# A change to a kernel

A Trainium2 kernel in raw Bass. Each change is traced through the code before it is run; then its result is given, and at the end why.

## The inputs

From the reference program:

~~~python
kernel_name = 'mk_metaformer_d1_conv_nchw256_0f2dba'
_drawn_inputs = setup_inputs
def setup_inputs(seed: int = 0):
    np.random.seed(seed)
    _w = jnp.asarray
    def _rec_inputs():
        import jax
        import jax.numpy as jnp
        _gk = jax.random.key(seed)
        x = -0.0009896 + 1 * jax.random.normal(jax.random.fold_in(_gk, 1), (2, 256, 56, 56), jnp.float32)
        return x
    x = _rec_inputs()
    def _L0_conv_setup():
        import jax, jax.numpy as jnp
        import numpy as np
        K = 7
        NH = 8
        def _window_start(L, k):
            i = jnp.arange(L)
            return jnp.clip(i - k // 2, 0, L - k)
        key = jax.random.key(seed)
        ks = jax.random.split(key, 5)
        B, C, H, W = (2, 256, 56, 56)
        return {'x': jax.random.normal(ks[0], (B, C, H, W), dtype=jnp.float32), 'w_qkv': jax.random.normal(ks[1], (3 * C, C), dtype=jnp.float32) * 0.02, 'b_qkv': jnp.zeros((3 * C,), dtype=jnp.float32), 'rpb': jax.random.normal(ks[2], (NH, 2 * K - 1, 2 * K - 1), dtype=jnp.float32) * 0.02, 'w_proj': jax.random.normal(ks[3], (C, C), dtype=jnp.float32) * 0.02, 'b_proj': jnp.zeros((C,), dtype=jnp.float32)}
    _L0_conv_all = _L0_conv_setup()
    _L0_conv_in = {k: v for k, v in _L0_conv_all.items() if k in ('w_qkv', 'b_qkv', 'rpb', 'w_proj', 'b_proj', )}
    del _L0_conv_all
    def _L0_ffn_setup():
        import jax, jax.numpy as jnp
        import numpy as np
        TOP_K = 2
        key = jax.random.key(seed)
        ks = jax.random.split(key, 4)
        B, L, D, H, E = (8, 4096, 256, 1024, 8)
        s = 0.02
        return {'x': jax.random.normal(ks[0], (B, L, D), jnp.float32), 'Wg': jax.random.normal(ks[1], (D, E), jnp.float32) * s, 'bg': jnp.zeros((E,), jnp.float32), 'W1': jax.random.normal(ks[2], (E, D, H), jnp.float32) * s, 'b1': jnp.zeros((E, H), jnp.float32), 'W2': jax.random.normal(ks[3], (E, H, D), jnp.float32) * s, 'b2': jnp.zeros((E, D), jnp.float32)}
    _L0_ffn_all = _L0_ffn_setup()
    _L0_ffn_in = {k: v for k, v in _L0_ffn_all.items() if k in ('Wg', 'bg', 'W1', 'b1', 'W2', 'b2', )}
    del _L0_ffn_all
    return {
        "x": x,
        "L0_conv_w_qkv": _L0_conv_in["w_qkv"],
        "L0_conv_b_qkv": _L0_conv_in["b_qkv"],
        "L0_conv_rpb": _L0_conv_in["rpb"],
        "L0_conv_w_proj": _L0_conv_in["w_proj"],
        "L0_conv_b_proj": _L0_conv_in["b_proj"],
        "L0_ffn_Wg": _L0_ffn_in["Wg"],
        "L0_ffn_bg": _L0_ffn_in["bg"],
        "L0_ffn_W1": _L0_ffn_in["W1"],
        "L0_ffn_b1": _L0_ffn_in["b1"],
        "L0_ffn_W2": _L0_ffn_in["W2"],
        "L0_ffn_b2": _L0_ffn_in["b2"],
    }
def setup_inputs(seed=0):
    import zlib
    import numpy as np
    out = dict(_drawn_inputs(seed))
    spreads = {'L0_conv_b_qkv': (0.0, 0.1),
     'L0_conv_b_proj': (0.0, 0.1),
     'L0_ffn_bg': (0.0, 0.1),
     'L0_ffn_b1': (0.0, 0.307),
     'L0_ffn_b2': (0.0, 0.1)}
    factors = {'L0_conv_w_qkv': 3.096, 'L0_conv_rpb': 28.237}
    for name, (base, spread) in spreads.items():
        noise = np.random.default_rng([zlib.crc32(name.encode()), seed]).standard_normal(out[name].shape)
        drawn = base * np.exp(spread * noise) if base else spread * noise
        out[name] = jnp.asarray(drawn.astype(out[name].dtype))
    for name, factor in factors.items():
        out[name] = (out[name] * factor).astype(out[name].dtype)
    return out
~~~

## The kernel

This version passes the check below. Parts that the changes do not touch are left out, as marked.

~~~python
import concourse.bass as bass
from concourse import mybir
from contextlib import ExitStack
F32 = mybir.dt.float32
F16 = mybir.dt.float16
BF16 = mybir.dt.bfloat16
I32 = mybir.dt.int32
U32 = mybir.dt.uint32
ALU = mybir.AluOpType
ACT = mybir.ActivationFunctionType
AX = mybir.AxisListType
B, C, H, W = 2, 256, 56, 56
TOKENS = B * H * W
KC = C // 128
NH, HD, WIN = 8, 32, 7
HALF = WIN // 2
QR, QC = 8, 8
TQ = QR * QC
QT = 112
HP = NH // 2
VW = 4 * HD + 2
VROW = HP * VW
KR, KCOL = QR + WIN - 1, QC + WIN - 1
KEYS = KR * KCOL
BANDS = H // QR
COLS = W // QC
BAND = QR * W
# ... lines 28 to 35 stand in the diff
PAD_R, PAD_C = BIAS_R + QR - 1, BIAS_C + QC - 1
RPB = 2 * WIN - 1
E, FH = 8, 1024
HC = FH // 128
ST = 256
CHOICES = 2 * TOKENS
NT = (CHOICES + E * (ST - 1)) // ST
SLOTS = NT * ST
CAP = TOKENS + ST
# ... lines 45 to 48 left out
WSCALE = 64.0
EW = KC * FH
WCH = EW // 2
MAXT = (TOKENS + ST - 1) // ST
BLK = 2 * TPG
def row_offset(r):
    return 0 if r == 0 else (-2 * HALF if r == BANDS - 1 else -HALF)
def key_col(t):
    return min(max(QC * t - HALF, 0), W - KCOL)
def split_on_act(act, w_in, hi):
    act.activation(hi, w_in, ACT.Copy, scale=WSCALE)
    return act.activation(w_in, w_in, ACT.Copy, scale=WSCALE)
def stage_a(nc, x, wqkv, bqk, bv, rpb, w1, ident, rpb_pad, rpb_cols, qk_hi, qk_lo, v_rows, bias, w1s):
    with ExitStack() as c:
        def sb(name, shape, dt):
            return c.enter_context(nc.sbuf_tensor(name, shape, dt))
        def sem(name):
            return c.enter_context(nc.semaphore(name))
# ... lines 67 to 84 left out
        v_sb = sb("a_v", [QT, 2, TPG * HP, VW], F16)
# ... lines 86 to 121 left out
        def by_row(t2):
            return t2.rearrange("p (r t w) -> p r t w", r=QR, t=COLS)
        def by_tile(buf, s, m):
            return buf[:, s, m, :].rearrange("p (r w t) -> p r t w", r=QR, t=COLS) if m < 2 else by_row(buf[:, s, m, :])
        def w1_part(n, e, s):
            return w1s[:, bass.ds(e, 1), n, s * WCH:(s + 1) * WCH].rearrange("p a n -> p (a n)")
        with nc.Block() as block:
            @block.sync
            def _(sp):
                def load(s, tok):
                    sp.dma_start(xg[:, s], x[bass.ds(tok, BAND), :].rearrange("(t p) c -> p t c", p=QT)
                                 ).then_inc(x_in[s], 16)
                def load_w1(s, e):
                    sp.dma_start(w1_in[:, s], w1[:, bass.ds(e, 1), s * WCH:(s + 1) * WCH
                                                 ].rearrange("p a n -> p (a n)")).then_inc(w1_ld[s], 16)
                def step(s, tok, e, left):
# ... lines 138 to 145 left out
                    sp.dma_start(qk_hi[:, :, bass.ds(tok, BAND)], o_hi[:, s]).then_inc(stored_hi[s], 16)
                    sp.dma_start(qk_lo[:, :, bass.ds(tok, BAND)], o_lo[:, s]).then_inc(stored_lo[s], 16)
                    sp.wait_ge(v_out, s + 1)
                    sp.dma_start(v_rows[bass.ds(tok, BAND), :].rearrange("(t p) c -> p t c", p=QT),
                                 v_sb[:, s].rearrange("p (t h) d -> p t (h d)", t=TPG)).then_inc(stored_v[s], 16)
                load(0, 0)
                sp.dma_start(id_a[:, :], ident).then_inc(ident_in, 16)
# ... lines 153 to 177 left out
            def _(dve):
# ... lines 179 to 193 left out
                def scale(s):
# ... lines 195 to 207 left out
                def step(s, last):
# ... lines 209 to 212 left out
                    for m in range(4):
                        dve.wait_ge(qh_ok, m + 1)
                        b = b_qk[:, m:m + 1]
                        if m < 2:
                            for t in range(COLS):
                                low = dve.scalar_tensor_tensor(
# ... lines 219 to 221 left out
                                    ALU.add, ALU.subtract)
                        else:
                            low = dve.scalar_tensor_tensor(o_lo[:, s, m, :], ps_q[:, m, 0:BAND], b, o_hi[:, s, m, :],
                                                           ALU.add, ALU.subtract)
                        if m == 0 and not last:
                            scale(1 - s)
# ... lines 228 to 235 left out
                    for t in range(0, TPG, 2):
                        dve.wait_ge(v_ok, t // 2 + 1)
                        add = dve.tensor_tensor(v_f[:, s, t:t + 2, :],
                                                ps_v[0:QT, t // 2, :].rearrange("p (t c) -> p t c", t=2),
                                                b_v[:, :].rearrange("p (a c) -> p a c", a=1).to_broadcast([QT, 2, C]),
                                                ALU.add)
                        add.then_inc(vf_ok if t else v_read, 1)
# ... lines 243 to 247 left out
                scale(0)
# ... lines 249 to 262 left out
            def _(act):
# ... lines 264 to 266 left out
                def roots(s):
                    act.wait_ge(var_ok, 1)
                    act.sem_inc(var_ok, -1)
                    act.activation(sd[:, s, :], st2[:, s, :, 1], ACT.Sqrt, bias=eps[:, :]).then_inc(sd_ok, 1)
# ... lines 271 to 278 left out
                def step(s, e, last):
# ... lines 280 to 283 left out
                    for m in range(4):
                        act.wait_ge(q_ok, m + 1)
                        act.activation(by_tile(o_hi, s, m), by_row(ps_q[:, m, 0:BAND]), ACT.Identity,
                                       bias=b_qk[:, m:m + 1]).then_inc(qh_ok, 1)
# ... lines 288 to 295 left out
                    act.copy(v_sb[:, s, :, 0:2 * HD], v_f[:, s].rearrange("p t (h d) -> p (t h) d", h=HP)
# ... lines 297 to 311 left out
            def _(pool):
                def split_w1(s, e, first):
                    pool.wait_ge(w1_hi, 1)
                    pool.sem_inc(w1_hi, -1)
                    for a, b in ((0, 128), (128, WCH)):
                        low = pool.tensor_tensor(w1_part(1, e, s)[:, a:b], w1_in[:, s, a:b], w1_part(0, e, s)[:, a:b],
                                                 ALU.subtract)
                        if a == 0 and not first:
# ... lines 320 to 323 left out
                pool.dma_start(pad[:, QR - 1:QR - 1 + RPB, QC - 1:QC - 1 + RPB], rpb).then_inc(pad_in, 16)
# ... lines 325 to 327 left out
                for j in range(QC):
                    pool.dma_start(rpb_cols[j], rpb_pad[:, :, QC - 1 - j:QC - 1 - j + BIAS_C]).then_inc(pad_in, 16)
                for s in range(2):
                    split_w1(s, 0, True)
                pool.wait_ge(pad_in, 32 + 16 * QC)
                for i in range(QR):
                    for h in range(2):
                        pool.dma_start(bias[h * TQ + i * QC:h * TQ + (i + 1) * QC],
                                       rpb_cols[:, h * HP:(h + 1) * HP, QR - 1 - i:QR - 1 - i + BIAS_R, :]
                                       ).then_inc(pad_in, 16)
                with pool.Fori(0, GROUPS // 2) as i:
                    for s in range(2):
                        pool.wait_ge(vh_ok, 1)
                        pool.sem_inc(vh_ok, -1)
                        pool.tensor_tensor(v_sb[:, s, :, 2 * HD + 2:VW],
                                           v_f[:, s].rearrange("p t (h d) -> p (t h) d", h=HP),
                                           v_sb[:, s, :, 0:2 * HD], ALU.subtract).then_inc(v_out, 1)
                        split_w1(s, i + 1, False)
                pool.wait_ge(pad_in, 32 + 16 * QC + 32 * QR)
            @block.tensor
            def _(pe):
# ... lines 349 to 358 left out
                def step(s, last):
                    pe.wait_ge(xt_ok, 1)
                    pe.sem_inc(xt_ok, -1)
                    for m in range(4):
                        for n in range(3 * KC):
                            (w, xx), k = parts[n % 3], n // 3
                            mm = pe.matmul(ps_q[:, m, 0:BAND], w[:, k, m * 128:(m + 1) * 128], xx[:, s, k, :],
# ... lines 366 to 369 left out
                    for t in range(TPG):
                        if last and t % 2 == 0:
                            pe.wait_ge(v_read, GROUPS - 1 + t // 2)
                        for n in range(3 * KC):
                            (w, xx), k = parts[n % 3], n // 3
                            mm = pe.matmul(ps_v[0:QT, t // 2, (t % 2) * C:(t % 2 + 1) * C],
                                           xx[:, s, k, t * QT:(t + 1) * QT], w[:, k, 2 * C:3 * C],
# ... lines 377 to 386 left out
def stage_b(nc, qk_hi, qk_lo, v_rows, bias, q_mask, k_mask, ident16, attn):
    with ExitStack() as c:
        def sb(name, shape, dt):
            return c.enter_context(nc.sbuf_tensor(name, shape, dt))
        def sem(name):
            return c.enter_context(nc.semaphore(name))
        K2 = 2 * KEYS
        LANES = 2 * TQ
        PVW = 2 * HD + 2
        id_b = sb("b_ident", [128, 128], F16)
        q_st1 = sb("b_q1", [128, 2, HP, 2, BAND], F16)
        q_st2 = sb("b_q2", [96, 2, HP, 2, BAND], F16)
        k_st1 = sb("b_k1", [128, 2, HP, KR * W], F16)
        k_st2 = sb("b_k2", [96, 2, HP, KR * W], F16)
        v_st = sb("b_v", [CK, COLS, 2, VROW], F16)
# ... lines 402 to 407 stand in the diff
        ps_s = c.enter_context(nc.psum_tensor("b_ps_s", [128, 4, 512], F32))
        ps_p = c.enter_context(nc.psum_tensor("b_ps_p", [128, 2, 1024], F16))
        ps_o = c.enter_context(nc.psum_tensor("b_ps_o", [128, 2, 512], F32))
        ident_in = sem("b_ident_in")
        q_mask_in = sem("b_q_mask_in")
# ... lines 413 to 418 stand in the diff
        p_ok = sem("b_p_ok")
        hi_ok = sem("b_hi_ok")
        lo_ok = sem("b_lo_ok")
        t_ok = sem("b_t_ok")
        pt_ok = sem("b_pt_ok")
        o_ok = sem("b_o_ok")
        norm = sem("b_norm")
        scaled = sem("b_scaled")
        o_free = sem("b_o_free")
# ... lines 428 to 434 stand in the diff
        SPS = COLS * SPT
        STEPS = TP * SPT
        CAST_LAG, READ_LAG, T_LAG, EVAC_LAG, V_LAG = 1, 4, 4, 4, 6
        NORM_LAG, FREE_LAG = 8, 9
        def earlier(k, lag, first):
# ... lines 440 to 445 stand in the diff
                sp.dma_start(id_b[:, :], ident16).then_inc(ident_in, 16)
                k_rows = ((k_st1, 0, 0, qk_hi), (k_st1, 32, 0, qk_lo), (k_st1, 64, 1, qk_hi),
                          (k_st1, 96, 1, qk_lo), (k_st2, 0, 0, qk_hi), (k_st2, 32, 1, qk_hi))
                q_rows = ((q_st1, 0, 0, qk_hi), (q_st1, 32, 0, qk_hi), (q_st1, 64, 1, qk_hi),
                          (q_st1, 96, 1, qk_hi), (q_st2, 0, 0, qk_lo), (q_st2, 32, 1, qk_lo))
                def load_k(s, r0, rows):
                    for dst, row, h, src in rows:
                        sp.dma_start(dst[row:row + 32, s, :, :],
                                     src[:, 2 + h, bass.ds(s * H * W + r0 * W, KR * W)].rearrange("(h d) n -> d h n", d=HD)
                                     ).then_inc(band_in[s], 16)
                def load_q(s, r, rows):
                    for dst, row, h, src in rows:
                        sp.dma_start(dst[row:row + 32, s, :, h, :],
                                     src[:, h, bass.ds(s * H * W + r * BAND, BAND)].rearrange("(h d) n -> d h n", d=HD)
                                     ).then_inc(band_in[s], 16)
                def load_mask(s, r):
                    cls = 0 if r == 0 else (2 if r == BANDS - 1 else 1)
                    sp.dma_start(k_st2[64:96, s], k_mask[cls].rearrange("p (a n) -> p a n", a=1
                                                                       ).to_broadcast([32, HP, KR * W])
                                 ).then_inc(band_in[s], 16)
                def load_part(s, r, r0, part):
                    if part in (0, 1):
                        load_k(s, r0, k_rows[3 * part:3 * part + 3])
                    elif part in (2, 3):
                        load_q(s, r, q_rows[3 * part - 6:3 * part - 3])
                    elif isinstance(r, int):
                        load_mask(s, r)
                    else:
# ... lines 474 to 489 stand in the diff
                                load_v(1, t, r0)
                            elif r_next is not None:
                                load_v(0, t, r0_next)
                            if r_next is not None and 1 <= t <= 5:
                                if t == 1:
                                    sp.wait_ge(qk_used, s + 1)
                                load_part(s, r_next, r0_next, t - 1)
                    if r_next is not None:
                        sp.sem_inc(qk_used, -2)
                    sp.sem_inc(o_out, -TP)
                for part in (0, 1, 4):
                    load_part(0, 0, 0, part)
                sp.wait_ge(q_clear, 2)
                for part in (2, 3):
                    load_part(0, 0, 0, part)
                for s in range(2):
                    sp.dma_start(q_st2[64:96, s].rearrange("p a h n -> p (a h) n"),
                                 q_mask.rearrange("p (a n) -> p a n", a=1).to_broadcast([32, 2 * HP, BAND])
                                 ).then_inc(q_mask_in, 16)
                for t in range(COLS):
# ... lines 510 to 512 left out
                pair(0, 0, 1, QR - HALF)
                with sp.Fori(1, BANDS - 2) as r:
                    pair(r, r * QR - HALF, r + 1, (r + 1) * QR - HALF)
                pair(BANDS - 2, (BANDS - 2) * QR - HALF, BANDS - 1, H - KR)
                pair(BANDS - 1, H - KR, None, None)
            @block.tensor
            def _(pe):
# ... lines 520 to 523 left out
                def scores(j):
                    s, t = j // SPS, j // SPT % COLS
                    if j % SPS == 0:
                        pe.wait_ge(band_in[s], 13 * 16)
                        pe.sem_inc(band_in[s], -13 * 16)
                    for u in range(2):
                        hp = 2 * (j % SPT) + u
                        for rows, q, k in ((128, q_st1, k_st1), (96, q_st2, k_st2)):
# ... lines 532 to 538 stand in the diff
                def transposes(j):
                    for u in range(2):
                        for half in range(2):
                            for n in range(2):
                                m = 4 * u + 2 * half + n
                                last = pe.transpose(ps_p[:, j % 2, m * LANES:(m + 1) * LANES],
                                                    p16[:, j % 4, half * K2 + u * KEYS + n * CK:][:, 0:128], id_b[:, :])
                    last.then_inc(t_ok, 1)
                def values(j, signal=None):
                    n = j // SPT
                    t = n % COLS
                    if j % SPT == 0:
                        pe.wait_ge(o_free, 1)
                        pe.sem_inc(o_free, -1)
                        pe.wait_ge(v_in[t], 32)
                        pe.sem_inc(v_in[t], -32)
                    for u in range(2):
                        hp = 2 * (j % SPT) + u
                        terms = [(m, half, part) for m in range(2) for half, part in ((0, 0), (0, 1), (1, 0))]
                        for i, (m, half, part) in enumerate(terms):
                            width = 2 * HD if part else PVW
                            at = hp * VW + part * PVW
                            last = pe.matmul(ps_o[:, n % 2, hp * PVW:hp * PVW + width], pt_sb[:, j % 4, 4 * u + 2 * half + m, :],
                                             v_st[:, t, m, at:at + width], start=i == 0, stop=i == len(terms) - 1)
# ... lines 563 to 566 left out
                def pair(first, last):
                    used = {q: 0 for q in (lo_ok, pt_ok)}
                    def take(q):
                        used[q] += 1
                        pe.wait_ge(q, used[q])
                    for k in range(STEPS + (V_LAG if last else 0)):
                        tr, va = (earlier(k, lag, first) for lag in (T_LAG, V_LAG))
                        if tr is not None and tr < STEPS:
                            take(lo_ok)
                        band_done = scores(k) if k < STEPS else False
                        if va is not None:
                            take(pt_ok)
                        if tr is not None and tr < STEPS:
                            transposes(tr)
                        if va is not None:
                            values(va, qk_used if band_done else None)
                    for q, n in used.items():
                        pe.sem_inc(q, -n)
                pair(True, False)
                with pe.Fori(1, BANDS - 1):
                    pair(False, False)
                pair(False, True)
            @block.vector
# ... lines 590 to 607 stand in the diff
                        dve.wait_ge(q, used[q])
                    def cast(j):
                        used[p_ok] += 2
                        dve.wait_ge(p_ok, used[p_ok])
                        dve.tensor_copy(p16[:, j % 4, 0:K2], s_sb[:, j % 4, :]).then_inc(hi_ok, 1)
                    def heads(n):
                        return ps_o[:, n % 2, 0:HP * PVW].rearrange("p (a d) -> p a d", d=PVW)
                    def invert(n):
                        take(o_ok)
                        dve.reciprocal(inv[:, n % 2, :], heads(n)[:, :, 2 * HD]).then_inc(norm, 1)
                    def normalise(n):
                        dve.wait_ge(stored[n % COLS], 32)
                        dve.sem_inc(stored[n % COLS], -32)
                        take(norm)
                        for h in range(2):
                            lanes = slice(h * TQ, (h + 1) * TQ)
                            done = dve.tensor_tensor(
                                o_sb[lanes, n % COLS], heads(n)[lanes, :, h * HD:(h + 1) * HD],
                                inv[lanes, n % 2, :].rearrange("p (a b) -> p a b", b=1).to_broadcast([TQ, HP, HD]),
                                ALU.mult)
                        done.then_inc(scaled, 1)
                    def release():
                        take(scaled)
                        dve.sem_inc(o_out, 1)
# ... lines 632 to 642 stand in the diff
                        if ca is not None and ca < STEPS:
                            cast(ca)
                        if n is not None:
                            normalise(n)
# ... lines 647 to 656 stand in the diff
            def _(act):
                def exponential(j, u):
                    act.wait_ge(m_ok, 2 * j + u + 1)
                    p = s_sb[:, j % 4, u * KEYS:(u + 1) * KEYS]
                    act.activation(p, p, ACT.Exp, bias=neg_max[:, j % 4, u:u + 1], scale=-1.0).then_inc(p_ok, 1)
                def pair(first, last):
                    used = 0
                    for k in range(STEPS + (EVAC_LAG if last else 0)):
                        if k < STEPS:
                            for u in range(2):
                                exponential(k, u)
                        ev = earlier(k, EVAC_LAG, first)
                        if ev is not None and ev < STEPS:
                            used += 1
                            act.wait_ge(t_ok, used)
                            act.copy(pt_sb[:, ev % 4, :, :].rearrange("p m q -> p (m q)").bitcast(I32),
                                     ps_p[0:CK, ev % 2, :].bitcast(I32)).then_inc(pt_ok, 1)
                    act.sem_inc(m_ok, -2 * STEPS)
                    act.sem_inc(t_ok, -used)
                pair(True, False)
                with act.Fori(1, BANDS - 1):
                    pair(False, False)
                pair(False, True)
# ... lines 680 to 685 stand in the diff
                        j = earlier(k, CAST_LAG, first)
                        if j is not None and j < STEPS:
                            used += 1
                            pool.wait_ge(hi_ok, used)
                            pool.tensor_tensor(p16[:, j % 4, K2:2 * K2], s_sb[:, j % 4, :], p16[:, j % 4, 0:K2],
                                               ALU.subtract).then_inc(lo_ok, 1)
                    pool.sem_inc(hi_ok, -used)
                pair(True, False)
                with pool.Fori(1, BANDS - 1):
                    pair(False, False)
                pair(False, True)
def stage_c(nc, x, attn, wproj, bproj, wg, bg, ident, w2, consts, tri, tok_no, x1_out, slots_dram, spare, carry, w2s):
    with ExitStack() as c:
        def sb(name, shape, dt):
            return c.enter_context(nc.sbuf_tensor(name, shape, dt))
        def sem(name):
            return c.enter_context(nc.semaphore(name))
# ... lines 703 to 716 left out
        at = sb("c_at", [128, KC, BAND], F32)
# ... lines 718 to 780 left out
        def rows(t, tok):
            return t[bass.ds(tok, BAND), :].rearrange("(t p) c -> p t c", p=QT)
        def w2_part(n, e, s):
            return w2s[:, bass.ds(e, 1), n, s * WCH:(s + 1) * WCH].rearrange("p a n -> p (a n)")
        with nc.Block() as block:
            @block.sync
            def _(sp):
                def load(s, tok):
                    sp.dma_start(a_sb[:, s], rows(attn, tok)).then_inc(a_in[s], 16)
                    sp.dma_start(x_sb[:, s], rows(x, tok)).then_inc(x_in[s], 16)
                def load_w2(s, e):
                    sp.dma_start(w_in[:, s], w2[:, bass.ds(e, 1), s * WCH:(s + 1) * WCH
                                                ].rearrange("p a n -> p (a n)")).then_inc(w2_ld[s], 16)
                def step(s, tok, e, last):
                    sp.wait_ge(x1_ok, s + 1)
                    sp.dma_start(rows(x1_out, tok), x1[:, s]).then_inc(st_x1[s], 16)
# ... lines 797 to 802 left out
                for dst, src in ((w_p[:, :, :], wproj), (w_g[:, :, :], wg), (id_c[:, :], ident)):
                    sp.dma_start(dst, src).then_inc(w_ld_c, 16)
                sp.dma_start(b_p[:, :], bproj.to_broadcast([QT, C])).then_inc(bp_in, 16)
                sp.dma_start(b_g[:, :], bg.to_broadcast([QT, E])).then_inc(k_in, 16)
                sp.dma_start(cf[:, :], consts[0:QT, :]).then_inc(k_in, 16)
                sp.dma_start(tok_sb[:, :], tok_no).then_inc(k_in, 16)
                sp.dma_start(tri_sb[:, :, :], tri).then_inc(tri_in, 16)
# ... lines 810 to 814 left out
                sp.dma_start(x1_out[TOKENS:TOKENS + ST, :], x[0:ST, :]).then_inc(spare_in, 16)
# ... lines 816 to 826 left out
            def _(pe):
# ... lines 828 to 839 left out
                def project():
                    pe.wait_ge(a_ev, 1)
                    pe.sem_inc(a_ev, -1)
                    for t in range(TPG):
                        for k in range(KC):
                            last = pe.matmul(ps_p[0:QT, t // 2, (t % 2) * C:(t % 2 + 1) * C],
                                             at[:, k, t * QT:(t + 1) * QT], w_p[:, k, :], start=k == 0, stop=k == KC - 1)
# ... lines 847 to 869 left out
                def step(s, first, last):
# ... lines 871 to 875 left out
                    if not first:
# ... lines 877 to 889 left out
            def _(act):
# ... lines 891 to 895 left out
                def roots(s):
                    act.wait_ge(var_ok, 1)
                    act.sem_inc(var_ok, -1)
                    act.activation(sd[:, s, :], st2[:, s, :, 1], ACT.Sqrt, bias=eps[:, :]).then_inc(sd_ok, 1)
# ... lines 900 to 907 left out
                def step(s, e, last):
                    if not last:
                        take(at[:, :, :], ps_a[:, :, 0:BAND], a_tr, a_ev)
# ... lines 911 to 915 left out
                take(at[:, :, :], ps_a[:, :, 0:BAND], a_tr, a_ev)
# ... lines 917 to 925 left out
            def _(pool):
                pool.wait_ge(bp_in, 16)
                pool.wait_ge(k_in, 48)
                def add_bias(s):
                    pool.wait_ge(x_in[s], 16)
                    pool.sem_inc(x_in[s], -16)
                    pool.tensor_tensor(x_sb[:, s], x_sb[:, s], b_p[:, :].rearrange("p (a c) -> p a c", a=1
                                                                                 ).to_broadcast([QT, TPG, C]), ALU.add
# ... lines 934 to 947 left out
                def send(s):
# ... lines 949 to 952 left out
                    for t in range(TPG):
                        for k in range(2):
                            b = 2 * t + k
                            pool.indirect_dma_start(out=slots_dram, out_offset=bass.IndirectOffsetOnAxis(
                                ap=slot[:, s, b:b + 1], axis=0), in_=xs[:, s, t, :], in_offset=None
                                                    ).then_inc(sent[s], 16)
                def step(s, sends, first, last):
# ... lines 960 to 963 left out
                    if not first:
# ... lines 965 to 980 left out
            def _(dve):
# ... lines 982 to 989 left out
                def residual_and_norm(s):
# ... lines 991 to 996 left out
                    dve.tensor_tensor(x1[:, s].rearrange("p (b t) c -> p b (t c)", b=2), ps_p[0:QT, :, :],
                                      x_sb[:, s].rearrange("p (b t) c -> p b (t c)", b=2), ALU.add).then_inc(stat, 1)
# ... lines 999 to 1038 left out
                def place(s, tile):
# ... lines 1040 to 1052 left out
                    dve.tensor_scalar(den[:, :], ex[:, :], 1.0, None, ALU.add).then_inc(step_ok, 1)
# ... lines 1054 to 1068 left out
                    dve.tensor_tensor(xs_f[:, s, :, TAIL + 1:TAIL + 1 + E], pairs[:, :, 0, :], pairs[:, :, 1, :],
                                      ALU.add).then_inc(row_ok, 1)
# ... lines 1071 to 1100 left out
def tables():
    import numpy as np
    p = np.arange(128)[:, None]
    route = [np.arange(E)[None] + 0 * p, CAP * np.arange(E)[None] + 0 * p, np.e + np.zeros((128, TPG))]
    tiles = [CAP * np.arange(E + 1), np.arange(NT), ST * np.arange(MAXT)]
    tri = np.zeros((QT, 2, QT), np.float32)
# ... lines 1107 to 1111 left out
    return (np.concatenate(route, 1).astype(np.float32), np.concatenate(tiles)[None].astype(np.float32), tri,
            spare, tok_no.astype(np.int32))
C_CONSTS = 2 * E + TPG
T_CONSTS = E + 1 + NT + MAXT
def stage_e(nc, slots_dram, spare, out, w1s, w2s, b1, b2, ident16, tiles, carry):
    with ExitStack() as c:
        def sb(name, shape, dt):
            return c.enter_context(nc.sbuf_tensor(name, shape, dt))
        def sem(name):
            return c.enter_context(nc.semaphore(name))
# ... lines 1122 to 1131 left out
        first = sb("e_first", [1, E + 1], F32)
# ... lines 1133 to 1176 left out
        with nc.Block() as block:
            @block.sync
            def _(sp):
                def load(j, n):
                    row = sp.value_load(row_no[0:1, bass.ds(n, 1)], min_val=0, max_val=ROWS - ST)
                    sp.dma_start(xg[:, j], slots_dram[bass.ds(row, ST), :].rearrange("(h p) c -> p h c", p=128)
                                 ).then_inc(xg_in[j], 16)
                sp.dma_start(tc[:, :], tiles).then_inc(t_in, 16)
# ... lines 1185 to 1189 left out
                for e in range(E // 2):
                    row = sp.value_load(pad_no[0:1, e:e + 1], min_val=0, max_val=ROWS - ST)
                    sp.dma_start(slots_dram[bass.ds(row, ST), :], spare).then_inc(pad_in, 16)
# ... lines 1193 to 1202 left out
            def _(pool):
                def send(j, n):
# ... lines 1205 to 1211 left out
                    for h in range(2):
                        pool.indirect_dma_start(out=out, out_offset=bass.IndirectOffsetOnAxis(
                            ap=xg[:, j, h, TAIL:TAIL + 1], axis=0), in_=y_sb[:, s, h, :], in_offset=None,
                            compute_op=ALU.add).then_inc(y_done, 16)
# ... lines 1216 to 1222 left out
            def _(pe):
# ... lines 1224 to 1232 left out
                def up(m, e, first):
# ... lines 1234 to 1236 left out
                    for hc in range(HC):
                        if not first or hc >= 4:
                            pe.wait_ge(gs_ok, hc - 3 + (0 if first else HC))
                        n = 0
                        for k in range(KC):
                            for w, p in ((0, 0), (0, 1), (1, 0)):
                                a = k * FH + hc * 128
                                mm = pe.matmul(ps_h[:, hc % 4, 0:ST],
                                               w1s[:, bass.ds(e, 1), w, a:a + 128].rearrange("p a n -> p (a n)"),
# ... lines 1246 to 1248 left out
                    if not first:
                        pe.sem_inc(gs_ok, -HC)
                def down(m, e):
                    s = m % 2
                    for h in range(2):
                        n = 0
                        for hc in range(HC):
                            for g, w in ((g_hi, 0), (g_hi, 1), (g_lo, 0)):
                                a = hc * C
                                mm = pe.matmul(ps_y[:, s, h * C:(h + 1) * C], g[:, s, hc, h * 128:(h + 1) * 128],
                                               w2s[:, bass.ds(e, 1), w, a:a + C].rearrange("p a n -> p (a n)"),
# ... lines 1260 to 1262 left out
                def expert(n):
                    return pe.value_load(tile_expert[0:1, bass.ds(n, 1)], min_val=0, max_val=E - 1)
# ... lines 1265 to 1282 left out
            def _(act):
                act.wait_ge(pad_ok, 1)
                for e in range(E // 2, E):
                    row = act.value_load(pad_no[0:1, e:e + 1], min_val=0, max_val=ROWS - ST)
                    act.dma_start(slots_dram[bass.ds(row, ST), :], spare).then_inc(pad_in, 16)
                act.wait_ge(b1_in, 16)
                act.wait_ge(tab_ok, 1)
                with act.Fori(0, NT // 2) as i:
                    for j in range(2):
                        e = act.value_load(tile_expert[0:1, bass.ds(2 * i + j, 1)], min_val=0, max_val=E - 1)
                        for hc in range(HC):
                            act.wait_ge(h_ok, j * HC + hc + 1)
                            act.activation(gf[:, hc % 4, :], ps_h[:, hc % 4, 0:ST], ACT.Gelu,
                                           bias=b1_sb[:, bass.ds(e * HC + hc, 1)], scale=1.0 / WSCALE).then_inc(g_ok, 1)
                    act.sem_inc(h_ok, -2 * HC)
            @block.vector
            def _(dve):
# ... lines 1300 to 1312 left out
                link(dve.tensor_reduce(n_t[:, :], fill[:, :, :], AX.X, ALU.add))
                link(dve.tensor_tensor_scan(n_end[:, 1:E + 1], ones[:, :], n_t[:, :], 0.0, ALU.mult, ALU.add))
                link(dve.scalar_tensor_tensor(first[:, :], n_end[:, :], -float(ST), at_expert, ALU.mult, ALU.add))
# ... lines 1316 to 1318 left out
                link(dve.tensor_reduce(expert_f[:, :], past[:, :, 0:E - 1], AX.X, ALU.add))
                link(dve.tensor_copy(tile_expert[:, :], expert_f[:, :]))
                link(dve.tensor_tensor(jump[:, :], first[:, 1:E + 1], first[:, 0:E], ALU.subtract))
# ... lines 1322 to 1324 left out
                link(dve.tensor_reduce(start[:, :], move[:, :, :], AX.X, ALU.add))
                dve.scalar_tensor_tensor(row_no[:, :], tile_no, float(ST), start[:, :], ALU.mult, ALU.add
# ... lines 1327 to 1343 left out
                def take_y(j, n, begins):
                    s = j % 2
                    e = dve.value_load(tile_expert[0:1, bass.ds(n, 1)], min_val=0, max_val=E - 1)
# ... lines 1347 to 1351 left out
                    dve.scalar_tensor_tensor(y_f[:, s], ps_y[:, s, :].rearrange("p (h c) -> p h c", h=2),
                                             1.0 / WSCALE, b2_sb[:, bass.ds(e, 1), :].to_broadcast([128, 2, C]),
                                             ALU.mult, ALU.add).then_inc(yf_ok, 1)
                    dve.wait_ge(yf_ok, 1)
                    dve.sem_inc(yf_ok, -1)
                    for h in range(2):
                        last = dve.tensor_scalar(y_sb[:, s, h, :], y_f[:, s, h, :],
                                                 xg_f[:, j, h, bass.ds(e + (TAIL + 1), 1)], None, ALU.mult)
# ... lines 1360 to 1378 left out
def col_windows(q):
    s = min(max(q - HALF, 0), W - WIN)
    return s, s + WIN
def masks():
    import numpy as np
    q = np.zeros((32, QR, W), np.float16)
    for i in range(QR):
        q[i, i, :] = 1
    for w in range(W):
        q[QR + w % MODC, :, w] = 1
    k = np.full((3, 32, KR, W), NEG, np.float16)
    for cls, r in enumerate((0, 1, BANDS - 1)):
        r0 = QR * r + row_offset(r)
        for i in range(QR):
            s = min(max(QR * r + i - HALF, 0), H - WIN) - r0
            k[cls, i, s:s + WIN, :] = 0
    for w in range(W):
        a, b = col_windows(w)
        k[:, QR + w % MODC, :, a:b] = 0
    return q.reshape(32, QR, COLS, QC).transpose(0, 1, 3, 2).reshape(32, BAND), k.reshape(3, 32, KR * W)
def program(nc, t, out):
    def scratch(name, shape, dt):
        return nc.dram_tensor(name, shape, dt, kind="Internal").ap()
    qk_hi = scratch("qk_hi", [128, 4, TOKENS], F16)
    qk_lo = scratch("qk_lo", [128, 4, TOKENS], F16)
    v_rows = scratch("v_rows", [TOKENS, VROW], F16)
    rpb_pad = scratch("rpb_pad", [NH, PAD_R, PAD_C], F32)
    rpb_cols = scratch("rpb_cols", [QC, NH, PAD_R, BIAS_C], F32)
    attn = scratch("attn", [TOKENS, C], F32)
    slots = scratch("slots", [ROWS, ROW], I32)
    with ExitStack() as c:
        w1s = c.enter_context(nc.sbuf_tensor("w1s", [128, E, 2, EW], F16))
        with nc.sbuf_tensor("bias", [2 * TQ, HP, BIAS_R, BIAS_C], F32) as bias:
            stage_a(nc, t["x"], t["wqkv"], t["bqk"], t["bv"], t["rpb"], t["w1"], t["ident"], rpb_pad, rpb_cols,
                    qk_hi, qk_lo, v_rows, bias, w1s)
# ... lines 1414 to 1420 stand in the diff
    import ml_dtypes
# ... lines 1422 to 1433 stand in the diff
        "rpb": inputs["L0_conv_rpb"],
        "wproj": inputs["L0_conv_w_proj"].T.reshape(KC, 128, C).transpose(1, 0, 2),
        "bproj": inputs["L0_conv_b_proj"].reshape(1, C),
        "wg": inputs["L0_ffn_Wg"].reshape(KC, 128, E).transpose(1, 0, 2),
        "bg": inputs["L0_ffn_bg"].reshape(1, E),
        "w1": inputs["L0_ffn_W1"].reshape(E, KC, 128, FH).transpose(2, 0, 1, 3).reshape(128, E, EW),
        "b1": inputs["L0_ffn_b1"].reshape(E * HC, 128).T,
        "w2": inputs["L0_ffn_W2"].reshape(E, HC, 128, C).transpose(2, 0, 1, 3).reshape(128, E, EW),
        "b2": inputs["L0_ffn_b2"].reshape(1, E * C),
        "ident": np.eye(128, dtype=np.float32),
        "ident16": np.eye(128, dtype=np.float16),
        "q_mask": q_mask,
        "k_mask": k_mask,
        "route": route,
        "tiles": tiles,
        "tri": tri.astype(ml_dtypes.bfloat16),
        "spare": spare,
        "tok_no": tok_no,
    }
    arrays = {f"in_{n}": np.ascontiguousarray(a) for n, a in arrays.items()}
    nc = bacc.Bacc("TRN2", target_bir_lowering=False, num_devices=1, dynamic_dma_scratch_size=4096)
    t = {n[3:]: nc.dram_tensor(n, a.shape, mybir.dt.from_np(a.dtype), kind="ExternalInput").ap()
         for n, a in arrays.items()}
# ... lines 1457 to 1460 stand in the diff
~~~

## The check

Each version is built for the chip and then run in the instruction-level simulator with its race detector on. The run must end, and the outputs must be finite and agree with the reference within bounds. A version can fail by a data race, a semaphore race, a deadlock, NaN or inf, wrong values, a read of memory that it has not written, or a refusal by the build. The simulator fills memory that was never written with NaN and refuses most reads of bytes that still belong to an earlier tile. The race detector takes semaphore waits and drains, with what follows from them, as order. Queue order serves between TensorE's matmuls and transposes, except in the row-tile case below; on another engine it does not order a compute instruction's write after an earlier compute instruction's read, whatever the distance. It also counts as data races, when nothing orders them, two engines on one PSUM bank and 32-partition quadrant, reads included; two matmuls from different row tiles of one tiling mode into one bank and quadrant; and two Pool instructions in which different Q7 cores both read or both write the same 16 partitions, the cores being counted from each operand's start partition. A wait on an engine's compute instruction covers its earlier compute instructions. Most reads of SBUF or PSUM bytes last written under another tensor's name are refused, padding included.

## Change 1, to the kernel above

~~~diff
--- before.py
+++ after.py
@@ -28,8 +28,8 @@
 GROUPS = TOKENS // BAND
 TPG = BAND // QT
 TILES = TOKENS // QT
-KC_ROWS = KR // 2
-CK = KC_ROWS * KCOL
+HCOL = KCOL // 2
+CK = KR * HCOL
 MODC = 24
 NEG = -30000.0
 BIAS_R, BIAS_C = KR + HALF * 2, KCOL + HALF * 2
@@ -402,6 +402,7 @@
         s_sb = sb("b_s", [LANES, 4, K2], F32)
         p16 = sb("b_p16", [LANES, 4, 2 * K2 + 32], F16)
         pt_sb = sb("b_pt", [CK, 4, 8, LANES], F16)
+        table = sb("b_table", [LANES, 3, 3, HP, KEYS], F32)
         neg_max = sb("b_neg_max", [LANES, 4, 2], F32)
         inv = sb("b_inv", [LANES, 2, HP], F32)
         o_sb = sb("b_o", [LANES, COLS, HP, HD], F32)
@@ -413,6 +414,7 @@
         band_in = [sem(f"b_band_in{i}") for i in range(2)]
         v_in = [sem(f"b_v_in{i}") for i in range(COLS)]
         clear = sem("b_clear")
+        table_ok = sem("b_table_ok")
         q_clear = sem("b_q_clear")
         s_ok = sem("b_s_ok")
         m_ok = sem("b_m_ok")
@@ -428,7 +430,7 @@
         o_out = sem("b_o_out")
         qk_used = sem("b_qk_used")
         stored = [sem(f"b_stored{i}") for i in range(COLS)]
-        grid = attn.rearrange("(b h w) c -> b h w c", b=B, h=H)
+        tiles = attn.rearrange("(b n q) c -> b n q c", b=B, q=TQ)
         v_grid = v_rows.rearrange("(b h w) c -> b h w c", b=B, h=H)
         TP = 2 * COLS
         SPT = HP // 2
@@ -440,6 +442,15 @@
             return k - lag if k >= lag else (None if first else k - lag + STEPS)
         def tile_of(j):
             return j // SPT if j is not None and j < STEPS and j % SPT == 0 else None
+        def spread_bias(engine, r_cls):
+            y = row_offset((0, 1, BANDS - 1)[r_cls]) + WIN - 1
+            for t_cls, t in enumerate((0, 1, COLS - 1)):
+                xx = key_col(t) - t * QC + WIN - 1
+                for hp in range(HP):
+                    last = engine.tensor_copy(
+                        table[:, r_cls, t_cls, hp, :].rearrange("p (a r w) -> p a r w", a=2, r=KR),
+                        bias[:, hp, y:y + KR, xx:xx + KCOL].rearrange("p r (a w) -> p a r w", a=2))
+            return last
         with nc.Block() as block:
             @block.sync
             def _(sp):
@@ -474,16 +485,16 @@
                         sp.sem_inc(band_in[s], 16)
                 def load_v(s, t, r0):
                     for j in range(2):
-                        sp.dma_start(v_st[:, t, j, :],
-                                     v_grid[s, bass.ds(r0 + j * KC_ROWS, KC_ROWS), key_col(t):key_col(t) + KCOL, :]
-                                     ).then_inc(v_in[t], 16)
+                        at = key_col(t) + j * HCOL
+                        sp.dma_start(v_st[:, t, j, :], v_grid[s, bass.ds(r0, KR), at:at + HCOL, :]).then_inc(v_in[t], 16)
                 def pair(r, r0, r_next, r0_next):
                     for s in range(2):
                         for t in range(COLS):
                             n = s * COLS + t
                             sp.wait_ge(o_out, n + 1)
                             for h in range(2):
-                                sp.dma_start(grid[s, bass.ds(r * QR, QR), t * QC:(t + 1) * QC, h * 128:(h + 1) * 128],
+                                sp.dma_start(tiles[s, bass.ds(r * COLS + t, 1), :, h * 128:(h + 1) * 128
+                                                   ].rearrange("a q c -> (a q) c"),
                                              o_sb[h * TQ:(h + 1) * TQ, t].rearrange("p a d -> p (a d)")
                                              ).then_inc(stored[t], 16)
                             if s == 0:
@@ -532,7 +543,8 @@
                             mm = pe.matmul(ps_s[:, j % 4, u * KEYS:(u + 1) * KEYS],
                                            q[0:rows, s, hp].rearrange("p h (q t) -> p t (h q)", t=COLS)[:, t, :],
                                            k[0:rows, s, hp, :].rearrange("p (r w) -> p r w", w=W
-                                                                         )[:, :, key_col(t):key_col(t) + KCOL],
+                                                                         )[:, :, key_col(t):key_col(t) + KCOL
+                                                                           ].rearrange("p r (a w) -> p a r w", a=2),
                                            start=q is q_st1, stop=q is q_st2)
                     mm.then_inc(s_ok, 1)
                     return j % SPS == SPS - 1
@@ -590,18 +602,19 @@
             def _(dve):
                 dve.memset(q_st1[:, :, :, :, :].rearrange("p s a h n -> p (s a h n)").bitcast(F32), 0.0).then_inc(q_clear, 1)
                 dve.memset(p16[:, :, :].rearrange("p a n -> p (a n)").bitcast(F32), 0.0).then_inc(clear, 1)
-                def bias_and_max(j, u, off):
+                spread_bias(dve, 0).then_inc(q_clear, 1)
+                dve.wait_ge(q_clear, 3)
+                def bias_and_max(j, u, r_cls):
                     t, hp = j // SPT % COLS, 2 * (j % SPT) + u
-                    y, xx = off + WIN - 1, key_col(t) - t * QC + WIN - 1
+                    t_cls = 0 if t == 0 else (2 if t == COLS - 1 else 1)
                     dve.wait_ge(s_ok, j + 1)
                     dve.tensor_tensor_reduce(
-                        out=s_sb[:, j % 4, u * KEYS:(u + 1) * KEYS].rearrange("p (r w) -> p r w", w=KCOL),
-                        in0=ps_s[:, j % 4, u * KEYS:(u + 1) * KEYS].rearrange("p (r w) -> p r w", w=KCOL),
-                        in1=bias[:, hp, y:y + KR, xx:xx + KCOL], scale=-1.0, scalar=3.0e38, op0=ALU.add, op1=ALU.min,
+                        out=s_sb[:, j % 4, u * KEYS:(u + 1) * KEYS], in0=ps_s[:, j % 4, u * KEYS:(u + 1) * KEYS],
+                        in1=table[:, r_cls, t_cls, hp, :], scale=-1.0, scalar=3.0e38, op0=ALU.add, op1=ALU.min,
                         accum_out=neg_max[:, j % 4, u:u + 1]).then_inc(m_ok, 1)
                 for t in range(COLS):
                     dve.sem_inc(stored[t], 32)
-                def pair(off, first, last):
+                def pair(r_cls, first, last):
                     used = {q: 0 for q in (p_ok, o_ok, norm, scaled)}
                     def take(q):
                         used[q] += 1
@@ -632,11 +645,11 @@
                         dve.sem_inc(o_free, 1)
                     for k in range(STEPS + (FREE_LAG + 1 if last else 0)):
                         if k < STEPS:
-                            bias_and_max(k, 0, off)
+                            bias_and_max(k, 0, r_cls)
                         if tile_of(earlier(k, FREE_LAG, first)) is not None:
                             release()
                         if k < STEPS:
-                            bias_and_max(k, 1, off)
+                            bias_and_max(k, 1, r_cls)
                         n, ca = tile_of(earlier(k, NORM_LAG, first)), earlier(k, CAST_LAG, first)
                         if n is not None:
                             invert(n)
@@ -647,10 +660,11 @@
                     used[s_ok] = STEPS
                     for q, n in used.items():
                         dve.sem_inc(q, -n)
-                pair(row_offset(0), True, False)
+                pair(0, True, False)
+                dve.wait_ge(table_ok, 1)
                 with dve.Fori(1, BANDS - 1):
-                    pair(row_offset(1), False, False)
-                pair(row_offset(BANDS - 1), False, True)
+                    pair(1, False, False)
+                pair(2, False, True)
                 for t in range(COLS):
                     dve.wait_ge(stored[t], 32)
             @block.scalar
@@ -680,6 +694,8 @@
             @block.gpsimd
             def _(pool):
                 pool.memset(q_st2[:, :, :, :, :].rearrange("p s a h n -> p (s a h n)").bitcast(F32), 0.0).then_inc(q_clear, 1)
+                spread_bias(pool, 1)
+                spread_bias(pool, 2).then_inc(table_ok, 1)
                 def pair(first, last):
                     used = 0
                     for k in range(STEPS + (CAST_LAG if last else 0)):
@@ -1414,7 +1430,7 @@
             stage_b(nc, qk_hi, qk_lo, v_rows, bias, t["q_mask"], t["k_mask"], t["ident16"], attn)
         w2s = c.enter_context(nc.sbuf_tensor("w2s", [128, E, 2, EW], F16))
         carry = c.enter_context(nc.sbuf_tensor("carry", [QT, E], F32))
-        stage_c(nc, t["x"], attn, t["wproj"], t["bproj"], t["wg"], t["bg"], t["ident"], t["w2"], t["route"], t["tri"],
+        stage_c(nc, t["x_tiles"], attn, t["wproj"], t["bproj"], t["wg"], t["bg"], t["ident"], t["w2"], t["route"], t["tri"],
                 t["tok_no"], out, slots, t["spare"], carry, w2s)
         stage_e(nc, slots, t["spare"], out, w1s, w2s, t["b1"], t["b2"], t["ident16"], t["tiles"], carry)
 def kernel(**inputs):
@@ -1422,12 +1438,14 @@
     import numpy as np
     import concourse.bacc as bacc
     from concourse.bass_utils import run_bass_kernel_spmd as run
+    rows = np.transpose(inputs["x"], (0, 2, 3, 1))
     q_mask, k_mask = masks()
     paired = 2 * C + np.arange(C).reshape(2, HP, HD).transpose(1, 0, 2).reshape(-1)
     order = np.concatenate([np.arange(2 * C), paired])
     route, tiles, tri, spare, tok_no = tables()
     arrays = {
-        "x": np.transpose(inputs["x"], (0, 2, 3, 1)).reshape(TOKENS, C),
+        "x": rows.reshape(TOKENS, C),
+        "x_tiles": rows.reshape(B, BANDS, QR, COLS, QC, C).transpose(0, 1, 3, 2, 4, 5).reshape(TOKENS, C),
         "wqkv": inputs["L0_conv_w_qkv"][order].T.reshape(KC, 128, 3 * C).transpose(1, 0, 2),
         "bqk": inputs["L0_conv_b_qkv"][:2 * C].reshape(4, 128).T,
         "bv": inputs["L0_conv_b_qkv"][order][2 * C:].reshape(1, C),
@@ -1457,4 +1475,5 @@
     out = nc.dram_tensor("out", [TOKENS + ST, C], F32, kind="ExternalOutput").ap()
     program(nc, t, out)
     got = run(nc, [arrays], core_ids=[0]).results[0]["out"]
-    return np.ascontiguousarray(np.transpose(got[:TOKENS].reshape(B, H, W, C), (0, 3, 1, 2)))
+    got = got[:TOKENS].reshape(B, BANDS, COLS, QR, QC, C).transpose(0, 5, 1, 3, 2, 4)
+    return np.ascontiguousarray(got.reshape(B, C, H, W))
~~~

### Trace

1. The diff, hunk by hunk.
 - Constants: `HCOL = KCOL // 2` = 7, `CK = KR * HCOL` = 98. `KC_ROWS` goes.
 - New SBUF `table` [128, 3, 3, 4, 196] F32, and new semaphore `table_ok`.
 - `tiles` view of `attn` replaces `grid`.
 - `spread_bias` copies windows of `bias` into `table`.
 - `load_v` splits keys by column halves. The store in `pair` goes to `tiles`.
 - `scores` permutes its moving operand.
 - DVE: `spread_bias(dve, 0)` increments `q_clear`, then waits for 3. `bias_and_max` reads `table`. `pair` takes a class, and there is a wait on `table_ok`.
 - Pool: classes 1 and 2, incrementing `table_ok`.
 - Stage C: `x_tiles` replaces `x`; on the host `x_tiles` is added beside `x`, and the output is un-tiled.

2. Space. `table` takes 9·4·196·4 = 28224 bytes per partition. The rest live in stage B: w1s 65536, bias 6400, ident 256, q_st 2·14336, k_st 2·12544, v_st 7·2·520·2 = 14560, s_sb 6272, p16 6528, pt_sb 8192, small tiles 64, o_sb 3584. With `table` the sum is 193376 bytes. The skill's usable size of about 208 KiB takes off 16 KiB of DMA scratch, where this kernel asks for only 4096 bytes; even by that figure it fits with more than 19000 to spare.

3. Is the window selection equal to the old one? `row_offset` gives 0, -3, -6, so y = 6, 3, 0, and y + 14 ≤ 20 = BIAS_R. For columns, t=0 gives xx = 6. For t=1, key_col = 5 and xx = 5-8+6 = 3; t=5 gives 37-40+6 = 3. For t=6, key_col = 42 and xx = 0. The three `t_cls` representatives 0, 1, 6 match all seven tiles. `BANDS` is 7, so representatives 0, 1, 6 serve bands 0, 1..5 and 6, as the three `pair` calls use them.

4. Key order. The table index is a·98 + r·7 + w for key column 7a+w. The matmul's moving operand is `"p r (a w) -> p a r w"` with a=2: counts 2, 14, 7, total 196, the same order into `ps_s`. The mask rows 64:96 of `k_st2` go through the same view, so mask and key stay together. It is one partition dim and three free dims, within a 4-D layout. The transposes take column block n·98 for n = 0, 1, which is a = 0, 1. `v_st[:, t, j, :]` loads rows r0..r0+13, columns key_col+7j..+6, so its partition is r·7+w. For t=6, j=1 the columns are 49..55, inside W. The orders agree.

5. Attention rows. The Q side is laid out as (r w t) per band, so lane = h·64 + 8r + w. The store writes `tiles[s, bass.ds(r * COLS + t, 1), :, ...]` with q = 64 rows. Each image has 3136/64 = 49 tiles, and the last index is 6·7+6 = 48. Source and destination are both [64, 128]. Host `x_tiles` is transposed (0,1,3,2,4,5), giving (b, band, t, r, w, c), the same order. The output inverse reshapes to (B, BANDS, COLS, QR, QC, C) and transposes (0,5,1,3,2,4), giving b, c, band, r, t, w: correct H and W. Norm, gate and experts work per token, and the row numbers follow the stored order. `x[0:ST, :]` only fills the extra rows. The key `in_x_tiles` becomes `t["x_tiles"]`.

6. Legality of the new operands. `spread_bias` uses SBUF on both sides, so Pool is allowed, with four dims. `bias_and_max` has one PSUM input, `ps_s`, and one SBUF input, `table`. That is legal for DVE.

7. `table` readers. Class 0 is written by DVE. Its twelfth copy increments `q_clear`, and DVE then waits for 3, which is the total of all increments, so it cannot pass before its own. Classes 1 and 2 are written by Pool, whose last copy increments `table_ok`. `dve.wait_ge(table_ok, 1)` stands before the `Fori`, and nothing earlier reads class 1 or 2. The wait on the last Pool copy covers the earlier ones. Every Pool copy starts at partition 0, so each core keeps its own partitions.

8. Can the new DVE wait deadlock? It needs the `q_st1` memset, the `q_st2` memset and the class 0 copies. None of these waits for SP, PE or ACT, so it ends.

9. `q_clear` on the SP side. Before the change there were two printed increments: DVE's memset of `q_st1` and Pool's memset of `q_st2`. SP has `sp.wait_ge(q_clear, 2)`, which then meant both. The diff adds a third increment by `spread_bias(dve, 0).then_inc(q_clear, 1)` and leaves the SP line at 2. Does anything order the third increment after the SP wait? DVE's path is memset `q_st1`, memset `p16`, twelve copies; nothing there waits for SP. Does anything order Pool's increment before it? DVE waits for 3 only after issuing the copies, so no. Value 2 can therefore be reached by {DVE memset, Pool memset} or by {DVE memset, DVE copies}.

10. What follows under the second pair. SP goes on to `load_part(0, 0, 0, 3)`, writing rows 0:64 of `q_st2`, and to the `q_mask` DMA into `q_st2[64:96]`, while Pool's memset over all of `q_st2` may be unfinished. The Trainium skill's architecture page says the engines are independent and meet only through semaphores. In likely timing the two memsets, of 3584 words each, finish before DVE's `p16` memset and twelve copies, so values would probably come out right. The ambiguity of the wait stands regardless of timing.

11. Remaining places. `used`, `s_ok`, `m_ok` and `stored` counts are unchanged. `load_v` still issues two DMAs of 16 each per tile, against `pe.wait_ge(v_in[t], 32)`.

12. Weighing. Layout, space and `table` ordering close. The one fault is the SP wait for 2 on a semaphore that now receives three increments from two engines with no order to that wait. A race detector should name it as a wait that different increments can meet. The unordered writes to `q_st2` are its consequence, so a data race report is the second possibility. The forecast is a semaphore race on `q_clear`.

Verdict before the run: it fails with a semaphore race (chance of passing: 6 in 100).

### Result

The version failed with a semaphore race.

~~~text
SemaphoreRace: DVE (I-4028) increments semaphore 149:b_q_clear from 2 to 3 and is not ordered after SP (I-947)'s wait for it >= 2, which can be met by Pool (I-5512) (incremented it to 1) and also by this update: on hardware the wait may pass after either.
~~~

## Trying a fix

Step 9 found this fault: SP (I-947) waits for `b_q_clear` >= 2, although DVE (I-4028), the class 0 table copy, is a third unordered increment beside Pool (I-5512). The repair must make SP count all three; both memsets are then covered.

~~~diff
--- before.py
+++ after.py
@@ -511,5 +511,5 @@
                 for part in (0, 1, 4):
                     load_part(0, 0, 0, part)
-                sp.wait_ge(q_clear, 2)
+                sp.wait_ge(q_clear, 3)
                 for part in (2, 3):
                     load_part(0, 0, 0, part)
~~~

Three increments are printed for `q_clear` and both waits now ask for 3, so neither can pass on a subset. The memsets of `q_st1` and `q_st2` then stand before the SP loads. No new cycle arises, since the class 0 copies wait for nothing from SP. Space is unchanged. A second fault in the table, the tile order or the permuted keys could still show, but the trace's arithmetic on them holds. Chance of passing: 90 in 100.

The patched version passed the check.

The pass confirms that three increments for a wait of 3 close the race; the patched version was not run on a chip. It cures the fault but adds more order than needed. The first query loads and the `q_mask` DMAs now also wait for the class 0 copies, which they do not use, so that overlap is given up. `dve.wait_ge(q_clear, 3)` likewise holds DVE for Pool's memset; a semaphore of its own for the copies would free both. So the try's sentence that the repair must make SP count all three is too strong: with that semaphore, SP's wait for 2 would again stand for both memsets.

## Why change 1 failed

An increment that a wait for at least a count does not count is safe when it is ordered after the wait, or after the increments that the wait counted; it races when it is ordered after neither and the wait can be met by it in place of one that was counted. Here the increment by the class 0 copies comes after DVE's own memset, but it is ordered neither after Pool's increment nor after SP's wait. Before the change 2 was the full count of `q_clear`, so the wait stood for both memsets.

A chip can be harmed: the architecture page says engines run in parallel and synchronise only through semaphores, so Pool's memset could zero `q_st2` after SP's DMAs filled it. That needs a late Pool memset; not run.

The trace in hindsight. The forecast was right. Steps 9 and 12 decided it and hold. The recount gives 193376 bytes, 12 copies per class, 49 tiles per image and 3584 words per memset, all as written. The timing remark in step 10 is an estimate that no run tests. The pass of the patched version, which keeps `table`, the key halves, `tiles` and `x_tiles`, agrees with steps 2 to 7 in the simulator.

To carry over. When a change adds an increment to a semaphore that already exists, list every wait on it in all engines and check that no subset including the new increment can meet an older threshold before the producers that threshold stood for are done.
